# A change to a kernel

A Trainium2 kernel in raw Bass. Each change is traced through the code before it is run; then its result is given, and at the end why.

## The inputs

From the reference program:

~~~python
kernel_name = 'mk_vit_tower_d1_tok_img512_r4_7d5888'
~~~

The reference program's inputs, by name, type and shape:

~~~text
x: float32 [64, 3, 64, 64]
L0_tok_W: float32 [128, 768]
L0_tok_b: float32 [128]
L0_attn_Wq: float32 [128, 128]
L0_attn_bq: float32 [128]
L0_attn_Wk: float32 [128, 128]
L0_attn_bk: float32 [128]
L0_attn_Wv: float32 [128, 128]
L0_attn_bv: float32 [128]
L0_attn_Wo: float32 [128, 128]
L0_attn_bo: float32 [128]
L0_ffn_ln_g: float32 [128]
L0_ffn_ln_b: float32 [128]
L0_ffn_w_r: float32 [8, 128]
L0_ffn_b_r: float32 [8]
L0_ffn_W1: float32 [8, 128, 512]
L0_ffn_b1: float32 [8, 512]
L0_ffn_W2: float32 [8, 512, 128]
L0_ffn_b2: float32 [8, 128]
~~~

## The kernel

This version passes the check below.

~~~python
from contextlib import ExitStack
import concourse.bass as bass
from concourse import mybir
BATCH, CHANNELS, IMG, PATCH, D = 64, 3, 64, 16, 128
SEQ = (IMG // PATCH) ** 2
TOKENS = BATCH * SEQ
PATCH_DIM = CHANNELS * PATCH * PATCH
HEADS = 8
DH = D // HEADS
EXPERTS, HID = 8, 512
EPS = 1e-5
SCALE = 1.0 / float(D) ** 0.5
P = 128
KC = PATCH_DIM // P
FC = HID // P
GROUPS = TOKENS // P
HALVES = 2
HG = GROUPS // HALVES
HT = TOKENS // HALVES
IPG = P // SEQ
HI = BATCH // HALVES
QKV_BANKS = ((3, 4, 5), (6, 7, 0))
SLOT_BANKS = (5, 6)
HID_BANKS = (7, 1)
OUT_BANKS = (3, 4)
TILES = (2 * HT - EXPERTS) // P + EXPERTS
ROUND = 3
ROUNDS = TILES // ROUND
assert ROUNDS * ROUND == TILES
MAX_TILES = HT // P
W2_AT, B1_AT, B2_AT = HID, 2 * HID, 2 * HID + FC
BUNDLE = B2_AT + D
DVE_SHARE = 5
CONSTS = 8
ROUTE_BANKS = (7, 2)
NMIN = 96
def vit_tower(nc, x_t, w_tok, w_attn, rows, cols, w_router, b_router, w1, b1, w2, b2, sorted_x, sorted_y, out):
    fp32, bf16, i32 = mybir.dt.float32, mybir.dt.bfloat16, mybir.dt.int32
    ALU = mybir.AluOpType
    ACT = mybir.ActivationFunctionType
    AX = mybir.AxisListType.X
    with ExitStack() as ctx:
        def sb(name, shape, dt=fp32):
            return ctx.enter_context(nc.sbuf_tensor(name, shape, dt))
        def sem(name):
            return ctx.enter_context(nc.semaphore(name))
        x_sb = sb("x_sb", [P, GROUPS * KC * P])
        patches_sb = x_sb[:].rearrange("p (g c t) -> p g c t", c=KC, t=P)
        slots_sb = x_sb[:, 0:HALVES * TILES * D].rearrange("p (n t d) -> p n t d", n=HALVES, d=D)
        wtok_sb = sb("wtok_sb", [P, KC, D])
        wqkvo = sb("wqkvo", [P, 4, D])
        rows_sb = sb("rows_sb", [P, 3, D])
        cols_sb = sb("cols_sb", [P, 4])
        wr_sb = sb("wr_sb", [P, EXPERTS])
        br_sb = sb("br_sb", [P, EXPERTS])
        experts = sb("experts", [P, EXPERTS * BUNDLE])
        bundle = experts[:].rearrange("p (e w) -> p e w", w=BUNDLE)
        ident = sb("ident", [P, P])
        mask16 = sb("mask16", [P, IPG])
        pick = sb("pick", [P, EXPERTS])
        below = sb("below", [P, P], bf16)
        ones = sb("ones", [P, P], bf16)
        full = sb("full", [P, MAX_TILES])
        tile_no = sb("tile_no", [P, TILES])
        ones8 = sb("ones8", [P, EXPERTS])
        zeros = sb("zeros", [P, D])
        h_sb = sb("h_sb", [P, GROUPS, D])
        hbo_sb = sb("hbo_sb", [P, GROUPS, D])
        z_sb = sb("z_sb", [P, GROUPS, D])
        n_sb = sb("n_sb", [P, GROUPS, D])
        acc = sb("acc", [P, GROUPS, D])
        y_t = sb("y_t", [P, HALVES, HT])
        q_t = sb("q_t", [P, HALVES, HT])
        k_t = sb("k_t", [P, HALVES, HT])
        spread = sb("spread", [P, HALVES, HI * HEADS * SEQ])
        q_bd = spread[:].rearrange("p n (i h s) -> p n i h s", h=HEADS, s=SEQ)
        p_bd = spread[:].rearrange("p n (g h i s) -> p n g h i s", h=HEADS, i=IPG, s=SEQ)
        v_sb = sb("v_sb", [P, HALVES * HG * HEADS * D])
        v_pad = v_sb[:].rearrange("p (n g h d) -> p n g h d", g=HG, h=HEADS, d=D)
        y_rows = v_sb[:, 0:HALVES * TILES * D]
        y_sb = y_rows.rearrange("p (n t d) -> p n t d", t=TILES, d=D)
        back = v_sb[:, HALVES * TILES * D:HALVES * (TILES + 2 * HG) * D].rearrange(
            "p (n k g d) -> p n k g d", k=2, g=HG, d=D)
        e_sb = sb("e_sb", [P, HALVES, HI, SEQ])
        pt_sb = sb("pt_sb", [P, HALVES, HG * HEADS, SEQ])
        att_t = sb("att_t", [P, HALVES, HT])
        hh_t = sb("hh_t", [P, HALVES, HT])
        slots_t = sb("slots_t", [P, 2, ROUND * P])
        hid = sb("hid", [P, 2, FC, P])
        wbuf = sb("wbuf", [P, ROUND, BUNDLE])
        st6 = sb("st6", [P, HG, 6])
        mv = sb("mv", [P, HG, 2])
        veps = sb("veps", [P, HG])
        r1 = sb("r1", [P, HG])
        rstd = sb("rstd", [P, HG])
        mx = sb("mx", [P, HALVES, HI])
        sm = sb("sm", [P, HALVES, HI])
        rs = sb("rs", [P, HALVES, HI])
        lg = sb("lg", [P, HG, EXPERTS])
        t8 = sb("t8", [P, HG, EXPERTS])
        oh = sb("oh", [P, HALVES, 2, HG, EXPERTS])
        top = sb("top", [P, HALVES, 2, HG])
        tmax = sb("tmax", [P, HG])
        gd = sb("gd", [P, HALVES, HG])
        gate = sb("gate", [P, HALVES, 2, HG])
        lg2 = sb("lg2", [P, HALVES, HG, EXPERTS])
        pick2 = sb("pick2", [P, HG, EXPERTS])
        before = sb("before", [P, HALVES, HG + 1, EXPERTS])
        before_bf = sb("before_bf", [P, HALVES, EXPERTS], bf16)
        more = sb("more", [P, EXPERTS, MAX_TILES])
        ntile = sb("ntile", [P, EXPERTS])
        tile_end = sb("tile_end", [P, EXPERTS])
        slot0 = sb("slot0", [P, EXPERTS])
        slot = sb("slot", [P, HG, EXPERTS])
        chosen = sb("chosen", [P, 2, HG, EXPERTS])
        dest_f = sb("dest_f", [P, 2, HG])
        dest = sb("dest", [P, HALVES, 2, HG], i32)
        ended = sb("ended", [P, TILES, EXPERTS])
        tile_f = sb("tile_f", [P, TILES])
        tile_expert = sb("tile_expert", [P, HALVES, TILES], i32)
        bank = [ctx.enter_context(nc.psum_tensor(f"bank{i}", [P, HT], fp32)) for i in range(8)]
        def spread_out(half, i):
            return p_bd[:, half, :, :, i].rearrange("p g h s -> p (g h) s")
        def v_diagonal(half, j):
            rows_ = v_pad[:, half, j].rearrange("p h d -> p (h d)")
            return bass.AP(tensor=rows_.tensor, offset=rows_.offset, ap=[rows_.ap[0], [D + DH, HEADS], [1, DH]])
        s_x = [sem(f"s_x{g}") for g in range(GROUPS)]
        s_w = [sem(f"s_w{e}") for e in range(EXPERTS)]
        (s_wtok, s_wattn, s_rows, s_cols, s_router) = (
            sem(n) for n in ("s_wtok", "s_wattn", "s_rows", "s_cols", "s_router"))
        (s_const, s_pool, s_vzero, s_dve) = (sem(n) for n in ("s_const", "s_pool", "s_vzero", "s_dve"))
        (s_patch, s_h, s_hbo, s_norm, s_tr, s_yt) = (
            sem(n) for n in ("s_patch", "s_h", "s_hbo", "s_norm", "s_tr", "s_yt"))
        (s_qkv, s_qt, s_kt, s_vp, s_qbd, s_qbda, s_sc, s_sub, s_exp, s_p) = (
            sem(n) for n in ("s_qkv", "s_qt", "s_kt", "s_vp", "s_qbd", "s_qbda", "s_sc", "s_sub", "s_exp", "s_p"))
        (s_pT, s_ptc, s_pbd, s_pbda, s_pv, s_at, s_o, s_z) = (
            sem(n) for n in ("s_pT", "s_ptc", "s_pbd", "s_pbda", "s_pv", "s_at", "s_o", "s_z"))
        (s_hht, s_lg, s_gdiff, s_gexp, s_counts, s_rank, s_dest, s_texp, s_hz) = (
            sem(n) for n in ("s_hht", "s_lg", "s_gdiff", "s_gexp", "s_counts", "s_rank", "s_dest", "s_texp", "s_hz"))
        s_clear = [sem(f"s_clear{n}") for n in range(HALVES)]
        s_scatter = [sem(f"s_scatter{n}") for n in range(HALVES)]
        s_slots = [[sem(f"s_slots{n}_{k}") for k in range(2)] for n in range(HALVES)]
        s_stored = [sem(f"s_stored{n}") for n in range(HALVES)]
        s_back = [[sem(f"s_back{n}_{j}") for j in range(HG)] for n in range(HALVES)]
        (s_st, s_slt, s_wcopy, s_hid, s_gelu, s_y, s_yo, s_acc, s_out) = (
            sem(n) for n in ("s_st", "s_slt", "s_wcopy", "s_hid", "s_gelu", "s_y", "s_yo", "s_acc", "s_out"))
        block = ctx.enter_context(nc.Block())
        @block.sync
        def _(sp):
            sp.dma_start(wtok_sb[:], w_tok).then_inc(s_wtok, 16)
            for g in range(GROUPS):
                sp.dma_start(patches_sb[:, g], x_t[:, g]).then_inc(s_x[g], 16)
                if g == HG - 1:
                    sp.dma_start(wqkvo[:], w_attn).then_inc(s_wattn, 16)
            sp.wait_ge(s_vzero, 3)
            for half in range(HALVES):
                sp.dma_start(sorted_x[half].rearrange("(t p) d -> p t d", p=P),
                             zeros[:].unsqueeze(1).to_broadcast([P, TILES, D])).then_inc(s_clear[half], 16)
            for e in range(EXPERTS):
                sp.dma_start(bundle[:, e, 0:HID], w1[:, e]).then_inc(s_w[e], 16)
                sp.dma_start(bundle[:, e, W2_AT:W2_AT + HID], w2[:, e]).then_inc(s_w[e], 16)
                sp.dma_start(bundle[:, e, B1_AT:B1_AT + FC], b1[:, e]).then_inc(s_w[e], 16)
                sp.dma_start(bundle[:, e, B2_AT:B2_AT + D],
                             bass.AP(tensor=b2.tensor, offset=e * D, ap=[[0, P], [1, D]])).then_inc(s_w[e], 16)
            def load_slots(half):
                sp.wait_ge(s_scatter[half], 16 * 2 * HG)
                tiles = sorted_x[half].rearrange("(t p) d -> p t d", p=P)
                sp.dma_start(slots_sb[:, half, 0:ROUND], tiles[:, 0:ROUND]).then_inc(s_slots[half][0], 16)
                sp.dma_start(slots_sb[:, half, ROUND:TILES], tiles[:, ROUND:TILES]).then_inc(s_slots[half][1], 16)
            def store_tiles(half, r):
                sp.wait_ge(s_yo, half * TILES + ROUND * (r + 1))
                tiles = sorted_y[half].rearrange("(t p) d -> p t d", p=P)
                at = slice(r * ROUND, (r + 1) * ROUND)
                sp.dma_start(tiles[:, at], y_sb[:, half, at]).then_inc(s_stored[half], 16)
            load_slots(0)
            store_tiles(0, 0)
            store_tiles(0, 1)
            load_slots(1)
            for r in range(2, ROUNDS):
                store_tiles(0, r)
            for r in range(ROUNDS):
                store_tiles(1, r)
            for half in range(HALVES):
                for j in range(HG):
                    g = half * HG + j
                    sp.wait_ge(s_acc, 2 * (g + 1))
                    sp.dma_start(out[:, g], acc[:, g]).then_inc(s_out, 16)
            sp.wait_ge(s_out, 16 * GROUPS)
        @block.gpsimd
        def _(pool):
            nc.gpsimd.memset(ident[:], 0.0).then_inc(s_pool, 1)
            nc.gpsimd.memset(mask16[:], 1.0).then_inc(s_pool, 1)
            nc.gpsimd.memset(ones[:], 1.0).then_inc(s_pool, 1)
            nc.gpsimd.memset(ones8[:], 1.0).then_inc(s_const, 1)
            nc.gpsimd.memset(before[:, :, 0], 0.0).then_inc(s_const, 1)
            nc.gpsimd.iota(pick[:], pattern=[[-1, EXPERTS]], base=EXPERTS, channel_multiplier=0,
                           allow_small_or_imprecise_dtypes=True).then_inc(s_const, 1)
            nc.gpsimd.iota(full[:], pattern=[[P, MAX_TILES]], base=0, channel_multiplier=0,
                           allow_small_or_imprecise_dtypes=True).then_inc(s_const, 1)
            nc.gpsimd.iota(tile_no[:], pattern=[[1, TILES]], base=0, channel_multiplier=0,
                           allow_small_or_imprecise_dtypes=True).then_inc(s_const, 1)
            pool.wait_ge(s_pool, 3)
            nc.gpsimd.affine_select(out=ident[:], in_=ident[:], compare_op=ALU.not_equal, fill=1.0, base=0,
                                    pattern=[[-1, P]], channel_multiplier=1).then_inc(s_const, 1)
            nc.gpsimd.affine_select(out=below[:], in_=ones[:], compare_op=ALU.is_gt, fill=0.0, base=0,
                                    pattern=[[1, P]], channel_multiplier=-1).then_inc(s_const, 1)
            nc.gpsimd.affine_select(out=mask16[:], in_=mask16[:], compare_op=ALU.is_ge, fill=0.0, base=0,
                                    pattern=[[-SEQ, IPG]], channel_multiplier=1).then_inc(s_pool, 1)
            pool.wait_ge(s_pool, 4)
            nc.gpsimd.affine_select(out=mask16[:], in_=mask16[:], compare_op=ALU.is_ge, fill=0.0, base=SEQ - 1,
                                    pattern=[[SEQ, IPG]], channel_multiplier=-1).then_inc(s_const, 1)
            nc.gpsimd.memset(v_pad[:, 1], 0.0).then_inc(s_vzero, 1)
            pool.wait_ge(s_rows, 16)
            for half in range(HALVES):
                pool.wait_ge(s_h, half + 1)
                hs = slice(half * HG, (half + 1) * HG)
                nc.gpsimd.tensor_tensor(hbo_sb[:, hs], h_sb[:, hs], rows_sb[:, 2:3].to_broadcast([P, HG, D]),
                                        ALU.add).then_inc(s_hbo, 1)
            for half in range(HALVES):
                pool.wait_ge(s_dest, half + 1)
                pool.wait_ge(s_clear[half], 16)
                for k in range(2):
                    for j in range(HG):
                        pool.indirect_dma_start(
                            out=sorted_x[half], out_offset=bass.IndirectOffsetOnAxis(ap=dest[:, half, k, j:j + 1], axis=0),
                            in_=n_sb[:, half * HG + j], in_offset=None).then_inc(s_scatter[half], 16)
                pool.wait_ge(s_z, half + 1)
                hs = slice(half * HG, (half + 1) * HG)
                nc.gpsimd.tensor_tensor(acc[:, hs], h_sb[:, hs], z_sb[:, hs], ALU.add).then_inc(s_hz, 1)
            for half in range(HALVES):
                pool.wait_ge(s_stored[half], 16 * ROUNDS)
                for j in range(HG):
                    for k in range(2):
                        pool.indirect_dma_start(
                            out=back[:, half, k, j], out_offset=None, in_=sorted_y[half],
                            in_offset=bass.IndirectOffsetOnAxis(ap=dest[:, half, k, j:j + 1], axis=0),
                        ).then_inc(s_back[half][j], 16)
        @block.tensor
        def _(pe):
            def patches(half):
                for j in range(HG):
                    g = half * HG + j
                    pe.wait_ge(s_x[g], 16)
                    for c in range(KC):
                        last = nc.tensor.matmul(bank[half][:, j * D:(j + 1) * D], patches_sb[:, g, c], wtok_sb[:, c],
                                                start=(c == 0), stop=(c == KC - 1))
                    last.then_inc(s_patch, 1)
            def transposes(to, src, done):
                for j in range(HG):
                    last = nc.tensor.transpose(to[:, j * P:(j + 1) * P], src(j), ident[:])
                last.then_inc(done, 1)
            def qkv(half):
                q_bank, k_bank, v_bank = QKV_BANKS[half]
                pe.wait_ge(s_yt, half + 1)
                nc.tensor.matmul(bank[q_bank][:], wqkvo[:, 0], y_t[:, half], start=True, stop=True).then_inc(s_qkv, 1)
                nc.tensor.matmul(bank[k_bank][:], wqkvo[:, 1], y_t[:, half], start=True, stop=True).then_inc(s_qkv, 1)
                for j in range(HG):
                    last = nc.tensor.matmul(bank[v_bank][:, j * D:(j + 1) * D], y_t[:, half, j * P:(j + 1) * P],
                                            wqkvo[:, 2], start=True, stop=True)
                last.then_inc(s_qkv, 1)
            def scores(half):
                pe.wait_ge(s_qbd, DVE_SHARE * (half + 1))
                pe.wait_ge(s_qbda, (HEADS - DVE_SHARE) * (half + 1))
                pe.wait_ge(s_kt, half + 1)
                for i in range(HI):
                    at = i * SEQ
                    n = NMIN if at + NMIN <= HT else SEQ
                    last = nc.tensor.matmul(bank[1 + half][:, at:at + n], q_bd[:, half, i].rearrange("p h s -> p (h s)"),
                                            k_t[:, half, at:at + n], start=True, stop=True)
                last.then_inc(s_sc, 1)
            def weighted(half):
                pe.wait_ge(s_pbd, DVE_SHARE * (half + 1))
                pe.wait_ge(s_pbda, (IPG - DVE_SHARE) * (half + 1))
                pe.wait_ge(s_vp, half + 1)
                for j in range(HG):
                    for hd in range(HEADS):
                        last = nc.tensor.matmul(bank[5 + half][:, j * P:(j + 1) * P], v_pad[:, half, j, hd],
                                                p_bd[:, half, j, hd].rearrange("p i s -> p (i s)"),
                                                start=(hd == 0), stop=(hd == HEADS - 1))
                last.then_inc(s_pv, 1)
            def project(half):
                pe.wait_ge(s_at, half + 1)
                for j in range(HG):
                    last = nc.tensor.matmul(bank[(7, 0)[half]][:, j * D:(j + 1) * D], att_t[:, half, j * P:(j + 1) * P],
                                            wqkvo[:, 3], start=True, stop=True)
                last.then_inc(s_o, 1)
            def router(half):
                pe.wait_ge(s_norm, HALVES + half + 1)
                transposes(bank[1 + half], rows_of(half), s_tr)
                pe.wait_ge(s_hht, half + 1)
                for j in range(HG):
                    last = nc.tensor.matmul(bank[ROUTE_BANKS[half]][:, j * EXPERTS:(j + 1) * EXPERTS],
                                            hh_t[:, half, j * P:(j + 1) * P], wr_sb[:], start=True, stop=True)
                last.then_inc(s_lg, 1)
            def rank(half):
                pe.wait_ge(s_counts, half + 1)
                to = bank[ROUTE_BANKS[half]]
                nc.tensor.matmul(to[:, 0:EXPERTS], below[:], before_bf[:, half], start=True, stop=True)
                nc.tensor.matmul(to[:, EXPERTS:2 * EXPERTS], ones[:], before_bf[:, half],
                                 start=True, stop=True).then_inc(s_rank, 1)
            def slots(r):
                half, q = divmod(r, ROUNDS)
                pe.wait_ge(s_slots[half][min(q, 1)], 16)
                if r >= 2:
                    pe.wait_ge(s_slt, r - 1)
                for j in range(ROUND):
                    last = nc.tensor.transpose(bank[SLOT_BANKS[r % 2]][:, j * P:(j + 1) * P],
                                               slots_sb[:, half, q * ROUND + j], ident[:])
                last.then_inc(s_st, 1)
            def up(n):
                r, b = divmod(n, ROUND)
                if b == 0:
                    pe.wait_ge(s_slt, r + 1)
                pe.wait_ge(s_wcopy, n + 1)
                if n >= 2:
                    pe.wait_ge(s_gelu, FC * (n - 1))
                for c in range(FC):
                    last = nc.tensor.matmul(bank[HID_BANKS[n % 2]][:, c * P:(c + 1) * P], wbuf[:, b, c * P:(c + 1) * P],
                                            slots_t[:, r % 2, b * P:(b + 1) * P], start=True, stop=True)
                last.then_inc(s_hid, 1)
            def down(n):
                b = n % ROUND
                pe.wait_ge(s_gelu, FC * (n + 1))
                if n >= 2:
                    pe.wait_ge(s_yo, n - 1)
                for c in range(FC):
                    last = nc.tensor.matmul(bank[OUT_BANKS[n % 2]][:, 0:D], hid[:, n % 2, c],
                                            wbuf[:, b, W2_AT + c * D:W2_AT + (c + 1) * D],
                                            start=(c == 0), stop=(c == FC - 1))
                last.then_inc(s_y, 1)
            def rows_of(half):
                return lambda j: n_sb[:, half * HG + j]
            def weights_of(half):
                return lambda j: e_sb[:, half, j * IPG:(j + 1) * IPG].rearrange("p i s -> p (i s)")
            pe.wait_ge(s_wtok, 16)
            patches(0)
            patches(1)
            pe.wait_ge(s_const, CONSTS)
            pe.wait_ge(s_wattn, 16)
            for half in range(HALVES):
                pe.wait_ge(s_norm, half + 1)
                if half:
                    pe.wait_ge(s_yt, half)
                transposes(bank[2], rows_of(half), s_tr)
                qkv(half)
                if half == 0:
                    scores(0)
            pe.wait_ge(s_p, 1)
            transposes(bank[3], weights_of(0), s_pT)
            pe.wait_ge(s_qt, HALVES)
            weighted(0)
            pe.wait_ge(s_kt, HALVES)
            pe.wait_ge(s_vp, HALVES)
            project(0)
            pe.wait_ge(s_yt, HALVES)
            scores(1)
            pe.wait_ge(s_router, 32)
            router(0)
            pe.wait_ge(s_p, 2)
            transposes(bank[4], weights_of(1), s_pT)
            rank(0)
            weighted(1)
            project(1)
            router(1)
            slots(0)
            up(0)
            for n in range(1, HALVES * TILES):
                if n % ROUND == ROUND - 1 and n + 1 < HALVES * TILES:
                    slots(n // ROUND + 1)
                up(n)
                down(n - 1)
                if n == 2:
                    rank(1)
            down(HALVES * TILES - 1)
        @block.scalar
        def _(act):
            act.dma_start(rows_sb[:], rows).then_inc(s_rows, 16)
            act.dma_start(cols_sb[:], cols).then_inc(s_cols, 16)
            act.dma_start(wr_sb[:], w_router).then_inc(s_router, 16)
            act.dma_start(br_sb[:], b_router).then_inc(s_router, 16)
            act.wait_ge(s_cols, 16)
            act.wait_ge(s_const, CONSTS)
            def projections(half):
                q_bank, k_bank, _ = QKV_BANKS[half]
                act.wait_ge(s_tr, half + 1)
                nc.scalar.activation(y_t[:, half], bank[2][:], ACT.Identity).then_inc(s_yt, 1)
                act.wait_ge(s_qkv, 3 * half + 1)
                nc.scalar.activation(q_t[:, half], bank[q_bank][:], ACT.Identity, bias=cols_sb[:, 0:1]).then_inc(s_qt, 1)
                act.wait_ge(s_qkv, 3 * half + 2)
                nc.scalar.activation(k_t[:, half], bank[k_bank][:], ACT.Identity, bias=cols_sb[:, 1:2]).then_inc(s_kt, 1)
                act.wait_ge(s_qt, half + 1)
                for hd in range(DVE_SHARE, HEADS):
                    nc.scalar.activation(q_bd[:, half, :, hd], q_t[:, half].rearrange("p (i s) -> p i s", s=SEQ),
                                         ACT.Copy, scale=mask16[:, hd:hd + 1]).then_inc(s_qbda, 1)
            def exponentials(half):
                act.wait_ge(s_sub, half + 1)
                nc.scalar.activation(e_sb[:, half], e_sb[:, half], ACT.Exp, scale=SCALE).then_inc(s_exp, 1)
            def spread_weights(half):
                act.wait_ge(s_ptc, half + 1)
                for i in range(DVE_SHARE, IPG):
                    nc.scalar.activation(spread_out(half, i), pt_sb[:, half], ACT.Copy,
                                         scale=mask16[:, i:i + 1]).then_inc(s_pbda, 1)
                act.wait_ge(s_pv, half + 1)
                nc.scalar.activation(att_t[:, half], bank[5 + half][:], ACT.Identity).then_inc(s_at, 1)
            def to_router(half):
                act.wait_ge(s_tr, HALVES + half + 1)
                nc.scalar.activation(hh_t[:, half], bank[1 + half][:], ACT.Identity, scale=cols_sb[:, 2:3],
                                     bias=cols_sb[:, 3:4]).then_inc(s_hht, 1)
            projections(0)
            exponentials(0)
            projections(1)
            spread_weights(0)
            to_router(0)
            exponentials(1)
            spread_weights(1)
            to_router(1)
            for half in range(HALVES):
                act.wait_ge(s_gdiff, half + 1)
                nc.scalar.activation(gate[:, half, 1], gd[:, half], ACT.Exp).then_inc(s_gexp, 1)
            def expert_round(r, buf):
                act.wait_ge(s_st, r + 1)
                nc.scalar.activation(slots_t[:, buf], bank[SLOT_BANKS[buf]][:, 0:ROUND * P], ACT.Identity,
                                     scale=cols_sb[:, 2:3], bias=cols_sb[:, 3:4]).then_inc(s_slt, 1)
                for b in range(ROUND):
                    n = r * ROUND + b
                    par = (buf * ROUND + b) % 2
                    act.wait_ge(s_hid, n + 1)
                    for c in range(FC):
                        nc.scalar.activation(hid[:, par, c], bank[HID_BANKS[par]][:, c * P:(c + 1) * P],
                                             ACT.Gelu, bias=wbuf[:, b, B1_AT + c:B1_AT + c + 1]).then_inc(s_gelu, 1)
            with act.Fori(0, HALVES * ROUNDS, 2) as r:
                expert_round(r, 0)
                expert_round(r + 1, 1)
        @block.vector
        def _(dve):
            chain = [0]
            def link(ins):
                chain[0] += 1
                ins.then_inc(s_dve, 1)
                dve.wait_ge(s_dve, chain[0])
            def statistics(src, half):
                for j in range(HG):
                    last = nc.vector.bn_stats(st6[:, j], src[:, half * HG + j])
                link(last)
                for j in range(HG):
                    last = nc.vector.bn_aggr(mv[:, j], st6[:, j])
                link(last)
                link(nc.vector.tensor_scalar(veps[:], mv[:, :, 1], EPS, None, ALU.add))
                link(nc.vector.tensor_scalar(rstd[:].bitcast(i32), veps[:].bitcast(i32), -0.5, float(0x5F3759DF),
                                             ALU.mult, ALU.add))
                for _ in range(3):
                    link(nc.vector.tensor_tensor(r1[:], rstd[:], rstd[:], ALU.mult))
                    link(nc.vector.scalar_tensor_tensor(r1[:], r1[:], -0.5, veps[:], ALU.mult, ALU.mult))
                    link(nc.vector.scalar_tensor_tensor(rstd[:], r1[:], 1.5, rstd[:], ALU.add, ALU.mult))
            def normalise(dst, src, half, done):
                for j in range(HG):
                    g = half * HG + j
                    last = nc.vector.tensor_scalar(dst[:, g], src[:, g], mv[:, j, 0:1], rstd[:, j:j + 1],
                                                   ALU.subtract, ALU.mult)
                last.then_inc(done, 1)
            def spread_q(half):
                dve.wait_ge(s_qt, half + 1)
                for hd in range(DVE_SHARE):
                    nc.vector.tensor_scalar(q_bd[:, half, :, hd], q_t[:, half].rearrange("p (i s) -> p i s", s=SEQ),
                                            mask16[:, hd:hd + 1], None, ALU.mult).then_inc(s_qbd, 1)
            def spread_v(half):
                dve.wait_ge(s_qkv, 3 * half + 3)
                for j in range(HG):
                    nc_last = nc.vector.tensor_tensor(
                        v_diagonal(half, j), bank[QKV_BANKS[half][2]][:, j * D:(j + 1) * D].rearrange("p (h d) -> p h d", d=DH),
                        rows_sb[:, 1].rearrange("p (h d) -> p h d", d=DH), ALU.add)
                nc_last.then_inc(s_vp, 1)
            nc.vector.memset(zeros[:], 0.0).then_inc(s_vzero, 1)
            nc.vector.memset(v_pad[:, 0], 0.0).then_inc(s_vzero, 1)
            dve.wait_ge(s_rows, 16)
            for half in range(HALVES):
                hs = slice(half * HG, (half + 1) * HG)
                dve.wait_ge(s_patch, HG * (half + 1))
                nc.vector.tensor_tensor(h_sb[:, hs], bank[half][:].rearrange("p (g d) -> p g d", d=D),
                                        rows_sb[:, 0:1].to_broadcast([P, HG, D]), ALU.add).then_inc(s_h, 1)
                dve.wait_ge(s_h, half + 1)
                statistics(h_sb, half)
                normalise(n_sb, h_sb, half, s_norm)
            dve.wait_ge(s_const, CONSTS)
            dve.wait_ge(s_vzero, 3)
            def below_maximum(half):
                sc = bank[1 + half][:].rearrange("p (i s) -> p i s", s=SEQ)
                dve.wait_ge(s_sc, half + 1)
                link(nc.vector.tensor_reduce(mx[:, half], sc, AX, ALU.max))
                nc.vector.tensor_tensor(e_sb[:, half], sc, mx[:, half].unsqueeze(2).to_broadcast([P, HI, SEQ]),
                                        ALU.subtract).then_inc(s_sub, 1)
            def over_sum(half):
                dve.wait_ge(s_exp, half + 1)
                link(nc.vector.tensor_reduce(sm[:, half], e_sb[:, half], AX, ALU.add))
                link(nc.vector.reciprocal(rs[:, half], sm[:, half]))
                nc.vector.tensor_tensor(e_sb[:, half], e_sb[:, half], rs[:, half].unsqueeze(2).to_broadcast([P, HI, SEQ]),
                                        ALU.mult).then_inc(s_p, 1)
            def spread_weights(half):
                dve.wait_ge(s_pT, half + 1)
                nc.vector.tensor_copy(pt_sb[:, half].rearrange("p a b -> p (a b)"), bank[3 + half][:]).then_inc(s_ptc, 1)
                dve.wait_ge(s_ptc, half + 1)
                for i in range(DVE_SHARE):
                    nc.vector.tensor_scalar(spread_out(half, i), pt_sb[:, half], mask16[:, i:i + 1], None,
                                            ALU.mult).then_inc(s_pbd, 1)
            def residual(half):
                hs = slice(half * HG, (half + 1) * HG)
                dve.wait_ge(s_hbo, half + 1)
                dve.wait_ge(s_o, half + 1)
                link(nc.vector.tensor_tensor(h_sb[:, hs], bank[(7, 0)[half]][:].rearrange("p (g d) -> p g d", d=D),
                                             hbo_sb[:, hs], ALU.add))
                statistics(h_sb, half)
                normalise(z_sb, h_sb, half, s_z)
                dve.wait_ge(s_z, half + 1)
                statistics(z_sb, half)
                dve.wait_ge(s_tr, half + 1)
                normalise(n_sb, z_sb, half, s_norm)
            def bc(small):
                return small.unsqueeze(2).to_broadcast([P, HG, EXPERTS])
            def best(half, k, logits):
                link(nc.vector.tensor_reduce(top[:, half, k], logits, AX, ALU.max))
                link(nc.vector.tensor_tensor(t8[:], logits, bc(top[:, half, k]), ALU.is_equal))
                link(nc.vector.tensor_tensor(pick2[:], t8[:], pick[:].unsqueeze(1).to_broadcast([P, HG, EXPERTS]), ALU.mult))
                link(nc.vector.tensor_reduce(tmax[:], pick2[:], AX, ALU.max))
                link(nc.vector.tensor_tensor(oh[:, half, k], pick2[:], bc(tmax[:]), ALU.is_equal))
            def choose(half):
                dve.wait_ge(s_lg, half + 1)
                link(nc.vector.tensor_tensor(
                    lg[:], bank[ROUTE_BANKS[half]][:, 0:HG * EXPERTS].rearrange("p (g e) -> p g e", e=EXPERTS),
                    br_sb[:].unsqueeze(1).to_broadcast([P, HG, EXPERTS]), ALU.add))
                best(half, 0, lg[:])
                link(nc.vector.scalar_tensor_tensor(lg2[:, half], oh[:, half, 0], -3e38, lg[:], ALU.mult, ALU.add))
                best(half, 1, lg2[:, half])
                nc.vector.tensor_tensor(gd[:, half], top[:, half, 1], top[:, half, 0], ALU.subtract).then_inc(s_gdiff, 1)
                link(nc.vector.tensor_tensor(t8[:], oh[:, half, 0], oh[:, half, 1], ALU.add))
                for j in range(HG):
                    link(nc.vector.tensor_tensor(before[:, half, j + 1], before[:, half, j], t8[:, j], ALU.add))
                nc.vector.tensor_copy(before_bf[:, half], before[:, half, HG]).then_inc(s_counts, 1)
            def place(half):
                dve.wait_ge(s_rank, half + 1)
                count = bank[ROUTE_BANKS[half]][:, EXPERTS:2 * EXPERTS]
                rank_ = bank[ROUTE_BANKS[half]][:, 0:EXPERTS]
                link(nc.vector.tensor_tensor(more[:], count.unsqueeze(2).to_broadcast([P, EXPERTS, MAX_TILES]),
                                             full[:].unsqueeze(1).to_broadcast([P, EXPERTS, MAX_TILES]), ALU.is_gt))
                link(nc.vector.tensor_reduce(ntile[:], more[:], AX, ALU.add))
                link(nc.vector.tensor_tensor_scan(tile_end[:], ones8[:], ntile[:], 0.0, ALU.mult, ALU.add))
                link(nc.vector.tensor_tensor(slot0[:], tile_end[:], ntile[:], ALU.subtract))
                link(nc.vector.scalar_tensor_tensor(slot0[:], slot0[:], float(P), rank_, ALU.mult, ALU.add))
                link(nc.vector.tensor_tensor(slot[:], before[:, half, 0:HG],
                                             slot0[:].unsqueeze(1).to_broadcast([P, HG, EXPERTS]), ALU.add))
                for k in range(2):
                    link(nc.vector.tensor_tensor(chosen[:, k], slot[:], oh[:, half, k], ALU.mult))
                link(nc.vector.tensor_reduce(dest_f[:], chosen[:], AX, ALU.add))
                nc.vector.tensor_copy(dest[:, half], dest_f[:]).then_inc(s_dest, 1)
                link(nc.vector.tensor_tensor(ended[:], tile_no[:].unsqueeze(2).to_broadcast([P, TILES, EXPERTS]),
                                             tile_end[:].unsqueeze(1).to_broadcast([P, TILES, EXPERTS]), ALU.is_ge))
                link(nc.vector.tensor_reduce(tile_f[:], ended[:], AX, ALU.add))
                nc.vector.tensor_scalar(tile_expert[:, half], tile_f[:], float(EXPERTS - 1), None,
                                        ALU.min).then_inc(s_texp, 1)
            def gates(half):
                dve.wait_ge(s_gexp, half + 1)
                link(nc.vector.tensor_scalar(tmax[:], gate[:, half, 1], 1.0, None, ALU.add))
                link(nc.vector.reciprocal(gate[:, half, 0], tmax[:]))
                link(nc.vector.tensor_tensor(gate[:, half, 1], gate[:, half, 1], gate[:, half, 0], ALU.mult))
            tile_row = tile_expert[0:1].rearrange("p n t -> p (n t)")
            def fetch(n, b):
                e = dve.value_load(tile_row[:, bass.ds(n, 1)], min_val=0, max_val=EXPERTS - 1)
                nc.vector.tensor_copy(wbuf[:, b], experts[:, bass.ds(e * BUNDLE, BUNDLE)]).then_inc(s_wcopy, 1)
            def output(n, b, par):
                dve.wait_ge(s_y, n + 1)
                nc.vector.tensor_tensor(y_rows[:, bass.ds(n * D, D)], bank[OUT_BANKS[par]][:, 0:D],
                                        wbuf[:, b, B2_AT:B2_AT + D], ALU.add).then_inc(s_yo, 1)
            def combine(half):
                dve.wait_ge(s_hz, half + 1)
                for j in range(HG):
                    g = half * HG + j
                    dve.wait_ge(s_back[half][j], 32)
                    for k in range(2):
                        nc.vector.scalar_tensor_tensor(acc[:, g], back[:, half, k, j], gate[:, half, k, j:j + 1],
                                                       acc[:, g], ALU.mult, ALU.add).then_inc(s_acc, 1)
                        dve.wait_ge(s_acc, 2 * g + k + 1)
            spread_q(0)
            spread_v(0)
            below_maximum(0)
            spread_q(1)
            spread_v(1)
            over_sum(0)
            spread_weights(0)
            residual(0)
            below_maximum(1)
            choose(0)
            over_sum(1)
            place(0)
            spread_weights(1)
            residual(1)
            choose(1)
            gates(0)
            gates(1)
            for e in range(EXPERTS):
                dve.wait_ge(s_w[e], 64)
            dve.wait_ge(s_texp, 1)
            def expert_tiles(first, end):
                with dve.Fori(0, (end - first) // (2 * ROUND)) as pair:
                    n0 = pair * (2 * ROUND) + first
                    for t in range(2 * ROUND):
                        output(n0 + t, t % ROUND, t % 2)
                        dve.wait_ge(s_yo, n0 + t + 1)
                        fetch(n0 + t + ROUND, t % ROUND)
            for n in range(ROUND):
                fetch(n, n)
            for n in range(ROUND):
                output(n, n, n % 2)
                dve.wait_ge(s_yo, n + 1)
                fetch(n + ROUND, n)
            place(1)
            dve.wait_ge(s_texp, 2)
            for n in range(ROUND, 2 * ROUND):
                output(n, n % ROUND, n % 2)
                dve.wait_ge(s_yo, n + 1)
                fetch(n + ROUND, n % ROUND)
            LAST = HALVES * TILES
            expert_tiles(2 * ROUND, LAST - 2 * ROUND)
            combine(0)
            for n in range(LAST - 2 * ROUND, LAST):
                output(n, n % ROUND, n % 2)
                if n + ROUND < LAST:
                    dve.wait_ge(s_yo, n + 1)
                    fetch(n + ROUND, n % ROUND)
            combine(1)
def kernel(**inputs):
    import numpy as np
    import concourse.bacc as bacc
    from concourse.bass_utils import run_bass_kernel_spmd
    a = {k: np.asarray(v) for k, v in inputs.items()}
    n_side = IMG // PATCH
    x = a["x"].reshape(BATCH, CHANNELS, n_side, PATCH, n_side, PATCH).transpose(1, 3, 5, 0, 2, 4)
    x = x.reshape(KC, P, GROUPS, P).transpose(1, 2, 0, 3)
    arrays = {
        "x_t": x,
        "w_tok": a["L0_tok_W"].T.reshape(KC, P, D).transpose(1, 0, 2),
        "w_attn": np.stack([a["L0_attn_" + n] for n in ("Wq", "Wk", "Wv", "Wo")]).transpose(1, 0, 2),
        "rows": np.broadcast_to(np.stack([a["L0_tok_b"], a["L0_attn_bv"], a["L0_attn_bo"]]), (P, 3, D)),
        "cols": np.stack([a[n] for n in ("L0_attn_bq", "L0_attn_bk", "L0_ffn_ln_g", "L0_ffn_ln_b")], axis=1),
        "w_router": a["L0_ffn_w_r"].T,
        "b_router": np.broadcast_to(a["L0_ffn_b_r"], (P, EXPERTS)),
        "w1": a["L0_ffn_W1"].transpose(1, 0, 2),
        "b1": a["L0_ffn_b1"].reshape(EXPERTS, FC, P).transpose(2, 0, 1),
        "w2": a["L0_ffn_W2"].reshape(EXPERTS, FC, P, D).transpose(2, 0, 1, 3),
        "b2": a["L0_ffn_b2"],
    }
    arrays = {k: np.ascontiguousarray(v) for k, v in arrays.items()}
    nc = bacc.Bacc("TRN2", target_bir_lowering=False, num_devices=1)
    args = [nc.dram_tensor(f"in_{k}", v.shape, mybir.dt.from_np(v.dtype), kind="ExternalInput").ap()
            for k, v in arrays.items()]
    args += [[nc.dram_tensor(f"{name}{half}", (TILES * P, D), mybir.dt.float32, kind="Internal").ap()
              for half in range(HALVES)] for name in ("sorted_x", "sorted_y")]
    out = nc.dram_tensor("out_tokens", (P, GROUPS, D), mybir.dt.float32, kind="ExternalOutput").ap()
    vit_tower(nc, *args, out)
    r = run_bass_kernel_spmd(nc, [{f"in_{k}": v for k, v in arrays.items()}], core_ids=[0])
    return r.results[0]["out_tokens"].transpose(1, 0, 2).reshape(BATCH, SEQ, D)
~~~

## The check

Each version is built for the chip and then run in the instruction-level simulator with its race detector on. The run must end, and the outputs must be finite and agree with the reference within bounds. A version can fail by a data race, a semaphore race, a deadlock, NaN or inf, wrong values, a read of memory that it has not written, or a refusal by the build. The simulator fills memory that was never written with NaN and refuses most reads of bytes that still belong to an earlier tile. The race detector takes semaphore waits and drains, with what follows from them, as order. Queue order serves between TensorE's matmuls and transposes, except in the row-tile case below; on another engine it does not order a compute instruction's write after an earlier compute instruction's read, whatever the distance. It also counts as data races, when nothing orders them, two engines on one PSUM bank and 32-partition quadrant, reads included; two matmuls from different row tiles of one tiling mode into one bank and quadrant; and two Pool instructions in which different Q7 cores both read or both write the same 16 partitions, the cores being counted from each operand's start partition. A wait on an engine's compute instruction covers its earlier compute instructions. Most reads of SBUF or PSUM bytes last written under another tensor's name are refused, padding included.

## Change 1, to the kernel above

~~~diff
--- before.py
+++ after.py
@@ -30,7 +30,8 @@
 MAX_TILES = HT // P
 W2_AT, B1_AT, B2_AT = HID, 2 * HID, 2 * HID + FC
 BUNDLE = B2_AT + D
-DVE_SHARE = 5
+Q_SHARE = 5
+P_SHARE = (5, 0)
 CONSTS = 8
 ROUTE_BANKS = (7, 2)
 NMIN = 96
@@ -259,8 +260,8 @@
                                             wqkvo[:, 2], start=True, stop=True)
                 last.then_inc(s_qkv, 1)
             def scores(half):
-                pe.wait_ge(s_qbd, DVE_SHARE * (half + 1))
-                pe.wait_ge(s_qbda, (HEADS - DVE_SHARE) * (half + 1))
+                pe.wait_ge(s_qbd, Q_SHARE * (half + 1))
+                pe.wait_ge(s_qbda, (HEADS - Q_SHARE) * (half + 1))
                 pe.wait_ge(s_kt, half + 1)
                 for i in range(HI):
                     at = i * SEQ
@@ -269,8 +270,8 @@
                                             k_t[:, half, at:at + n], start=True, stop=True)
                 last.then_inc(s_sc, 1)
             def weighted(half):
-                pe.wait_ge(s_pbd, DVE_SHARE * (half + 1))
-                pe.wait_ge(s_pbda, (IPG - DVE_SHARE) * (half + 1))
+                pe.wait_ge(s_pbd, sum(P_SHARE[:half + 1]))
+                pe.wait_ge(s_pbda, IPG * (half + 1) - sum(P_SHARE[:half + 1]))
                 pe.wait_ge(s_vp, half + 1)
                 for j in range(HG):
                     for hd in range(HEADS):
@@ -361,7 +362,6 @@
             rank(0)
             weighted(1)
             project(1)
-            router(1)
             slots(0)
             up(0)
             for n in range(1, HALVES * TILES):
@@ -369,7 +369,9 @@
                     slots(n // ROUND + 1)
                 up(n)
                 down(n - 1)
-                if n == 2:
+                if n == ROUND + 1:
+                    router(1)
+                if n == 2 * ROUND + 1:
                     rank(1)
             down(HALVES * TILES - 1)
         @block.scalar
@@ -389,15 +391,19 @@
                 act.wait_ge(s_qkv, 3 * half + 2)
                 nc.scalar.activation(k_t[:, half], bank[k_bank][:], ACT.Identity, bias=cols_sb[:, 1:2]).then_inc(s_kt, 1)
                 act.wait_ge(s_qt, half + 1)
-                for hd in range(DVE_SHARE, HEADS):
+                for hd in range(Q_SHARE, HEADS):
                     nc.scalar.activation(q_bd[:, half, :, hd], q_t[:, half].rearrange("p (i s) -> p i s", s=SEQ),
                                          ACT.Copy, scale=mask16[:, hd:hd + 1]).then_inc(s_qbda, 1)
             def exponentials(half):
                 act.wait_ge(s_sub, half + 1)
                 nc.scalar.activation(e_sb[:, half], e_sb[:, half], ACT.Exp, scale=SCALE).then_inc(s_exp, 1)
             def spread_weights(half):
+                if P_SHARE[half] == 0:
+                    act.wait_ge(s_pT, half + 1)
+                    nc.scalar.activation(pt_sb[:, half].rearrange("p a b -> p (a b)"), bank[3 + half][:],
+                                         ACT.Identity).then_inc(s_ptc, 1)
                 act.wait_ge(s_ptc, half + 1)
-                for i in range(DVE_SHARE, IPG):
+                for i in range(P_SHARE[half], IPG):
                     nc.scalar.activation(spread_out(half, i), pt_sb[:, half], ACT.Copy,
                                          scale=mask16[:, i:i + 1]).then_inc(s_pbda, 1)
                 act.wait_ge(s_pv, half + 1)
@@ -410,17 +416,14 @@
             exponentials(0)
             projections(1)
             spread_weights(0)
+            exponentials(1)
             to_router(0)
-            exponentials(1)
             spread_weights(1)
-            to_router(1)
-            for half in range(HALVES):
+            def gate_exponentials(half):
                 act.wait_ge(s_gdiff, half + 1)
                 nc.scalar.activation(gate[:, half, 1], gd[:, half], ACT.Exp).then_inc(s_gexp, 1)
+            gate_exponentials(0)
             def expert_round(r, buf):
-                act.wait_ge(s_st, r + 1)
-                nc.scalar.activation(slots_t[:, buf], bank[SLOT_BANKS[buf]][:, 0:ROUND * P], ACT.Identity,
-                                     scale=cols_sb[:, 2:3], bias=cols_sb[:, 3:4]).then_inc(s_slt, 1)
                 for b in range(ROUND):
                     n = r * ROUND + b
                     par = (buf * ROUND + b) % 2
@@ -428,7 +431,11 @@
                     for c in range(FC):
                         nc.scalar.activation(hid[:, par, c], bank[HID_BANKS[par]][:, c * P:(c + 1) * P],
                                              ACT.Gelu, bias=wbuf[:, b, B1_AT + c:B1_AT + c + 1]).then_inc(s_gelu, 1)
-            with act.Fori(0, HALVES * ROUNDS, 2) as r:
+            expert_round(0, 0)
+            to_router(1)
+            expert_round(1, 1)
+            gate_exponentials(1)
+            with act.Fori(2, HALVES * ROUNDS, 2) as r:
                 expert_round(r, 0)
                 expert_round(r + 1, 1)
         @block.vector
@@ -460,7 +467,7 @@
                 last.then_inc(done, 1)
             def spread_q(half):
                 dve.wait_ge(s_qt, half + 1)
-                for hd in range(DVE_SHARE):
+                for hd in range(Q_SHARE):
                     nc.vector.tensor_scalar(q_bd[:, half, :, hd], q_t[:, half].rearrange("p (i s) -> p i s", s=SEQ),
                                             mask16[:, hd:hd + 1], None, ALU.mult).then_inc(s_qbd, 1)
             def spread_v(half):
@@ -499,7 +506,7 @@
                 dve.wait_ge(s_pT, half + 1)
                 nc.vector.tensor_copy(pt_sb[:, half].rearrange("p a b -> p (a b)"), bank[3 + half][:]).then_inc(s_ptc, 1)
                 dve.wait_ge(s_ptc, half + 1)
-                for i in range(DVE_SHARE):
+                for i in range(P_SHARE[half]):
                     nc.vector.tensor_scalar(spread_out(half, i), pt_sb[:, half], mask16[:, i:i + 1], None,
                                             ALU.mult).then_inc(s_pbd, 1)
             def residual(half):
@@ -510,6 +517,7 @@
                                              hbo_sb[:, hs], ALU.add))
                 statistics(h_sb, half)
                 normalise(z_sb, h_sb, half, s_z)
+            def renormalise(half):
                 dve.wait_ge(s_z, half + 1)
                 statistics(z_sb, half)
                 dve.wait_ge(s_tr, half + 1)
@@ -578,6 +586,19 @@
                         nc.vector.scalar_tensor_tensor(acc[:, g], back[:, half, k, j], gate[:, half, k, j:j + 1],
                                                        acc[:, g], ALU.mult, ALU.add).then_inc(s_acc, 1)
                         dve.wait_ge(s_acc, 2 * g + k + 1)
+            def transposed(r, buf):
+                dve.wait_ge(s_st, r + 1)
+                nc.vector.tensor_scalar(slots_t[:, buf], bank[SLOT_BANKS[buf]][:, 0:ROUND * P], cols_sb[:, 2:3],
+                                        cols_sb[:, 3:4], ALU.mult, ALU.add).then_inc(s_slt, 1)
+            def expert_round(r, buf, last=False):
+                for b in range(ROUND):
+                    n = r * ROUND + b
+                    output(n, b, (buf * ROUND + b) % 2)
+                    if not last:
+                        dve.wait_ge(s_yo, n + 1)
+                        fetch(n + ROUND, b)
+                    if b == 0 and not last:
+                        transposed(r + 1, 1 - buf)
             spread_q(0)
             spread_v(0)
             below_maximum(0)
@@ -586,45 +607,35 @@
             over_sum(0)
             spread_weights(0)
             residual(0)
+            renormalise(0)
             below_maximum(1)
+            over_sum(1)
             choose(0)
-            over_sum(1)
             place(0)
-            spread_weights(1)
-            residual(1)
-            choose(1)
-            gates(0)
-            gates(1)
             for e in range(EXPERTS):
                 dve.wait_ge(s_w[e], 64)
             dve.wait_ge(s_texp, 1)
-            def expert_tiles(first, end):
-                with dve.Fori(0, (end - first) // (2 * ROUND)) as pair:
-                    n0 = pair * (2 * ROUND) + first
-                    for t in range(2 * ROUND):
-                        output(n0 + t, t % ROUND, t % 2)
-                        dve.wait_ge(s_yo, n0 + t + 1)
-                        fetch(n0 + t + ROUND, t % ROUND)
-            for n in range(ROUND):
-                fetch(n, n)
-            for n in range(ROUND):
-                output(n, n, n % 2)
-                dve.wait_ge(s_yo, n + 1)
-                fetch(n + ROUND, n)
+            for b in range(ROUND):
+                fetch(b, b)
+            residual(1)
+            dve.wait_ge(s_cols, 16)
+            transposed(0, 0)
+            expert_round(0, 0)
+            renormalise(1)
+            expert_round(1, 1)
+            choose(1)
+            expert_round(2, 0)
             place(1)
             dve.wait_ge(s_texp, 2)
-            for n in range(ROUND, 2 * ROUND):
-                output(n, n % ROUND, n % 2)
-                dve.wait_ge(s_yo, n + 1)
-                fetch(n + ROUND, n % ROUND)
-            LAST = HALVES * TILES
-            expert_tiles(2 * ROUND, LAST - 2 * ROUND)
+            gates(0)
+            gates(1)
+            expert_round(3, 1)
+            with dve.Fori(2, ROUNDS - 1) as pair:
+                expert_round(2 * pair, 0)
+                expert_round(2 * pair + 1, 1)
             combine(0)
-            for n in range(LAST - 2 * ROUND, LAST):
-                output(n, n % ROUND, n % 2)
-                if n + ROUND < LAST:
-                    dve.wait_ge(s_yo, n + 1)
-                    fetch(n + ROUND, n % ROUND)
+            expert_round(2 * ROUNDS - 2, 0)
+            expert_round(2 * ROUNDS - 1, 1, last=True)
             combine(1)
 def kernel(**inputs):
     import numpy as np
~~~

### Trace

1. The diff, hunk by hunk.
 - `DVE_SHARE` becomes `Q_SHARE = 5` and `P_SHARE = (5, 0)`.
 - `scores` and `weighted`: the wait counts on s_qbd, s_qbda, s_pbd and s_pbda.
 - PE tail: `router(1)` moves from before `slots(0)` into the tile loop at `n == ROUND + 1`. `rank(1)` moves from n = 2 to `n == 2 * ROUND + 1`.
 - ACT `spread_weights`: for half 1 it copies bank 4 to pt_sb and increments s_ptc.
 - ACT order: `exponentials(1)` goes before `to_router(0)`. The gate exponentials are split. The slots_t copy leaves `expert_round`. Rounds 0 and 1 are unrolled with `to_router(1)` between them.
 - DVE: `residual` is split into `residual` and `renormalise`. `transposed` (slots_t, s_slt) and `expert_round` are new, and the tail is reordered.

2. Constants. TILES = (1024 − 8)//128 + 8 = 15, ROUND = 3, ROUNDS = 5, so there are 30 tiles and 10 rounds. HG = 4, FC = 4, IPG = 8, HEADS = 8.

3. Spread counts. `scores` waits s_qbd ≥ 5, 10 and s_qbda ≥ 3, 6, as before. `weighted(0)` waits s_pbd ≥ 5 and s_pbda ≥ 8 − 5 = 3. `weighted(1)` waits s_pbd ≥ 5 and s_pbda ≥ 16 − 5 = 11, and ACT supplies 3 + 8 = 11. The counts agree.

4. s_ptc has two incrementing engines. Can a wait be met by the wrong one? DVE raises it once, for half 0. ACT raises it only after its own `act.wait_ge(s_ptc, half + 1)` for half 0, hence after the DVE increment. The two increments are ordered, so this closes.

5. Bank 4 is now read by ACT. The earlier writer is `transposes(bank[4], weights_of(1), s_pT)`, and ACT waits s_pT ≥ 2. The next writer of bank 4 is `down(1)`, which follows `weighted(1)`; that waits for the s_pbda increments ACT makes after the copy. ACT's p_bd writes into half 1 of `spread` follow s_pT ≥ 2, which PE raises after `scores(1)` has read q_bd there. Both are ordered.

6. DVE order at the front. `renormalise(0)` raises s_norm to 3 and `below_maximum(1)` waits s_sc ≥ 2. PE runs `scores(1)` before `router(0)`. ACT's `exponentials(1)` needs s_sub ≥ 2, from `below_maximum(1)`, and no longer waits behind `to_router(0)`. `over_sum(1)` then has s_exp = 2, and `choose(0)` has s_lg = 1 after `to_router(0)`. No cycle here.

7. Start of the experts. DVE issues `fetch(0..2)`, then `residual(1)`, which waits s_o ≥ 2 from `project(1)`. PE has issued `project(1)` before `slots(0)`, so `transposed(0, 0)` gets s_st = 1. Its operands are bank 5 as the one PSUM tensor input and two fp32 pointer scalars from cols_sb, with s_cols ≥ 16 waited for. The Trainium skill's PSUM page limits a VectorE instruction to one PSUM tensor input, and pointer scalars do not count, so this is legal. Bank 7, written by `up(0)`, was last read by `place(0)`; `up(0)` waits s_wcopy ≥ 1, and `fetch(0)` is queued after `place(0)`, so the wait covers it.

8. First PE trips.
 - `up(0)`: s_slt ≥ 1, s_wcopy ≥ 1.
 - n = 1: `up(1)`; `down(0)` waits s_gelu ≥ 4.
 - n = 2: `slots(1)`; `up(2)` waits s_gelu ≥ 4; `down(1)` waits s_gelu ≥ 8.
 - n = 3: `up(3)` waits s_slt ≥ 2, s_wcopy ≥ 4 and s_gelu ≥ 8; `down(2)` waits s_gelu ≥ 12 and s_yo ≥ 1.
 - DVE gives s_slt = 2 in `transposed(1, 1)` after `output(0)` and `fetch(3, 0)`; `slots(1)` precedes any PE wait that needs it. ACT's `expert_round(0, 0)` handles tiles 0, 1 and 2 and leaves s_gelu = 12. All these waits can be met.

9. Middle trip, n = 4 = ROUND + 1. PE program order is `up(4)`, `down(3)`, then `router(1)`. `up(4)` waits s_wcopy ≥ 5 and s_gelu ≥ 4·3 = 12, both reachable. `down(3)` executes `pe.wait_ge(s_gelu, FC * (n + 1))` with n = 3, so s_gelu ≥ 16. Who supplies increments 13 to 16? Only the Gelu of tile 3, which is `n = r * ROUND + b` with r = 1, b = 0, in ACT's `expert_round(1, 1)`.

10. What stands before it on ACT? The order is `expert_round(0, 0)`, `to_router(1)`, `expert_round(1, 1)`. `to_router(1)` begins with `act.wait_ge(s_tr, HALVES + half + 1)`, that is s_tr ≥ 4. The only increments of s_tr are the `transposes(..., s_tr)` calls: two in the first PE loop, one in `router(0)`, one in `router(1)`. The fourth is therefore in `router(1)`, which PE reaches only after `down(3)`.

11. Is there an escape? ACT blocks at s_tr = 3 with s_gelu = 12; PE blocks in `down(3)` at s_gelu = 12, needing 16. Each engine stream runs in its own order, and a wait blocks all later instructions in it. DVE cannot help: it raises neither semaphore. After `renormalise(1)` sets s_norm = 4, DVE enters `expert_round(1, 1)`, where `output(3)` waits s_y ≥ 4 and also stops, since `down(3)` never issues. The cycle is `down(3)` → Gelu of tile 3 → `to_router(1)` → `router(1)` → `down(3)`. Timing and data play no part.

12. Remaining places. Bank 2 in `router(1)` was last read by `below_maximum(1)`, covered by s_norm ≥ 4. `renormalise(1)` waits s_z ≥ 2 before overwriting mv. The half 1 slots are first needed at n = 14 (`slots(5)`), after `place(1)` in program order. None of these gives an earlier fault. The Fori bounds `2, HALVES * ROUNDS, 2` and `2, ROUNDS - 1` cover rounds 4 to 9 on ACT and 4 to 7 on DVE, with rounds 8 and 9 after them.

13. Weighing. The new PSUM read, the shared s_ptc and the moved waits in the front part close. The cycle in steps 9 to 11 is certain on every schedule, and no race found precedes it. The forecast is a deadlock between PE and ACT around `router(1)`, with s_gelu at 12 and s_tr at 3.

Verdict before the run: it deadlocks (chance of passing: 2 in 100).

### Result

The version deadlocked.

~~~text
DeadlockException: Deadlock detected!
simulate(): machine quiescent with 18 timeline(s) still parked — deadlock:
  core 0 I-1032: parked on SemWait { wait: SyncWait { sync_type: semaphore, id: 129, ant_name: Some("s_tr"), wait_mode: sem_ge_imm, wait_value: Some(4), wait_reg: None }, receive_overhead_ns: 8 }
  core 0 I-103: parked on SemWait { wait: SyncWait { sync_type: semaphore, id: 182, ant_name: Some("s_yo"), wait_mode: sem_ge_imm, wait_value: Some(6), wait_reg: None }, receive_overhead_ns: 0 }
  core 0 I-1578: parked on SemWait { wait: SyncWait { sync_type: semaphore, id: 181, ant_name: Some("s_y"), wait_mode: sem_ge_imm, wait_value: Some(4), wait_reg: None }, receive_overhead_ns: 7 }
[cut]
~~~

## Trying a fix

Steps 9 to 11 found this fault. The printed `s_tr` wait for 4 is the one in `to_router(1)`, and the `s_y` wait for 4 is `output(3)`. A repair must issue `router(1)` before `down(3)` and after `down(2)`, which `renormalise(1)` needs.

~~~diff
--- before.py
+++ after.py
@@ -370,5 +370,5 @@
                 up(n)
                 down(n - 1)
-                if n == ROUND + 1:
+                if n == ROUND:
                     router(1)
                 if n == 2 * ROUND + 1:
~~~

At n = 3, `down(2)` frees DVE to finish `expert_round(0, 0)` and raise `s_norm` to 4. ACT has finished Gelu 2 and can answer `router(1)` before Gelu 3. `rank(1)` at n = 7 needs `choose(1)`, which needs only tiles up to 5. Bank 2 has no other live user then. The remaining risk is a race that the deadlock hid in the reordered DVE tail; the waits recounted there all close. Chance of passing: 88 in 100.

The patched version passed the check.

The run confirms this place for `router(1)`, not on a chip. The patch cures: PE answers `to_router(1)` before it needs Gelu 3. The cause's "A repair must issue `router(1)` before `down(3)`" holds only with the orders of ACT and DVE kept; putting `to_router(1)` between the Gelus of tiles 3 and 4, with `router(1)` where it was, also breaks this cycle by the code (not run). Putting it after the whole of `expert_round(1, 1)` would close another cycle: `router(1)` waits for `s_hht` of 2, and ACT would first wait for `up(5)`, which PE issues after `router(1)`. Given up is the placing of `up(4)` and `down(3)` ahead of `router(1)`.

## Why change 1 failed

Each engine's queue runs in order, so a wait holds back every increment behind it, and two queues deadlock when each stands at a wait for an increment that lies behind the other's wait. Here the Scalar queue put `to_router(1)` before Gelu 3, while the Tensor queue put its partner behind the wait for Gelu 3. Before the change `router(1)` stood ahead of `slots(0)`, and `to_router(1)` ahead of the Gelus. A chip would hang too (not run).

The trace in hindsight. The forecast was right, and by the right cause. Steps 9 to 11 decided it, and the message agrees with step 11.

One sentence of step 12 is false: ACT's `Fori(2, HALVES * ROUNDS, 2)` covers rounds 2 to 9, not 4 to 9. The slip does not bear on the forecast, since ACT never reaches that loop.

The deadlocked run does not settle all the closings in step 12 for this version. The patched version passed with those lines kept, ACT's Fori bound included; it differs only in the trip that issues `router(1)`.

To carry over. When work is moved on in-order queues, take each wait that was moved or whose increment was moved. List which waits stand ahead of its increment on the other queue, and check that none of them needs, directly or through further queues, an increment that lies behind the first wait.
